# A change to a kernel

A Trainium2 kernel in raw Bass. Each change is traced through the code before it is run; then its result is given, and at the end why.

## The inputs

The reference program's inputs, by name, type and shape:

~~~text
L0_attn_x: float32 [1, 2048, 128]
L0_attn_Wq: float32 [16, 128]
L0_attn_bq: float32 [16]
L0_attn_Wk: float32 [16, 128]
L0_attn_bk: float32 [16]
L0_attn_Wv: float32 [128, 128]
L0_attn_bv: float32 [128]
L0_attn_gamma: float32 [1]
L0_ffn_gate_w: float32 [128, 64]
L0_ffn_gate_bias: float32 [64]
L0_ffn_all_gate_proj: float32 [64, 128, 96]
L0_ffn_all_up_proj: float32 [64, 128, 96]
L0_ffn_all_down_proj: float32 [64, 96, 128]
L0_ffn_sh_gate: float32 [128, 192]
L0_ffn_sh_up: float32 [128, 192]
L0_ffn_sh_down: float32 [192, 128]
L1_attn_W_off: float32 [128, 64]
L1_attn_b_off: float32 [64]
L1_attn_W_attn: float32 [128, 32]
L1_attn_b_attn: float32 [32]
L1_attn_W_out: float32 [128, 128]
L1_attn_b_out: float32 [128]
L1_ffn_gate_w: float32 [8, 128]
L1_ffn_gate_up_proj: float32 [8, 1024, 128]
L1_ffn_down_proj: float32 [8, 128, 512]
~~~

## The kernel

This version passes the check below. Parts that the changes do not touch are left out, as marked.

~~~python
import math
from contextlib import ExitStack
import concourse.bass as bass
import numpy as np
from concourse import mybir
P = 128
T = 2048
NT = T // P
BANK = 512
CH = 512
NC = T // CH
H = 8
DQK, DV = 2, 16
G = 2
HG = H // G
KROWS = 9 * DQK
KSC = KROWS + 3
EPS = 1e-5
E0, TOP0, SCALE0 = 64, 6, 2.5
E1, TOP1 = 8, 2
HP, PT = 32, 4
H0, SH = 96, 192
TILES0 = (T * TOP0 + E0 * (P - 1)) // P
PAIRS0 = (TILES0 + 1) // 2
BLOCKS0 = E0 * T // P
NXP = 6
NYP = 4
I1 = 512
XW = P + 1 + 2 * E1
TILES1 = (T * TOP1 + E1 * (P - 1)) // P
NXG = 8
F32_COLS = [("ident", P), ("ksel", 2), ("qsel", 2), ("bval", 1), ("aval", 1), ("pmask", 2), ("selx", P), ("amask", 8),
            ("bdmask", 64), ("vx", P), ("vy", P), ("ones", P), ("selw", 2 * P), ("k16", NT), ("tri", E1 * E1), ("tileno", TILES1), ("own", TILES1), ("tok", NT + 1), ("base0", E0), ("jno", 2)]
BF_COLS = [("identb", P), ("ud", P), ("selb", 4 * P), ("sela", 2 * P), ("before", P), ("onesb", P)]
def columns(cols):
    at, out = 0, {}
    for name, n in cols:
        out[name] = (at, at + n)
        at += n
    return out, at
FC, NF = columns(F32_COLS)
BC, NB = columns(BF_COLS)
def constants():
    c = {}
    p = np.arange(P)
    c["ident"] = c["identb"] = np.eye(P)
    row = p % 32
    k_part = np.where(row < KROWS, row % 3, 0)
    q_part = np.where(row < KROWS, row % 9 // 3, 0)
    c["ksel"] = -np.stack([k_part >= 1, k_part >= 2], 1).astype(float)
    c["qsel"] = -np.stack([q_part >= 1, q_part >= 2], 1).astype(float)
    c["bval"] = (p % 16)[:, None]
    c["aval"] = (p % 8)[:, None]
    c["pmask"] = p[:, None] // 32 % 2 == np.arange(2)[None, :]
    c["selx"] = p[:, None] % 16 == p[None, :] % 16
    c["amask"] = p[:, None] // 16 == np.arange(8)[None, :]
    c["bdmask"] = np.repeat(p[:, None] // 16 == np.arange(8)[None, :], 8, axis=1)
    angle = 2 * np.pi * p / P
    u = np.stack([np.cos(angle), np.sin(angle)], 1).astype(np.float32)
    u = ((u.view(np.uint32) + 0x8000) & 0xFFFF0000).astype(np.uint32).view(np.float32).astype(np.float64)
    ud = np.zeros((P, P))
    for h in range(HG):
        for d in range(DQK):
            for j in range(3):
                ud[32 * h + 9 * d + j] = u[:, d]
    c["ud"] = ud
    nxt = (p + 1) % P
    inv = np.linalg.inv(np.stack([u, u[nxt]], 1))
    for name, d in (("vx", 0), ("vy", 1)):
        m = np.zeros((P, P))
        m[p, p] = inv[:, d, 0]
        m[nxt, p] = inv[:, d, 1]
        c[name] = m
    c["ones"] = np.ones((P, P))
    selw, sela, selb = np.zeros((P, 2, P)), np.zeros((P, 2, P)), np.zeros((P, 4, P))
    for m in range(2):
        selw[64 + 16 * m + p // 8, m, p] = 1
        sela[32 + 16 * m + p // 8, m, p] = 1
    for k in range(4):
        selb[8 * k + p // 16, k, p] = 1
    c["selw"], c["sela"], c["selb"] = selw.reshape(P, -1), sela.reshape(P, -1), selb.reshape(P, -1)
    c["k16"] = np.tile(P * np.arange(NT), (P, 1))
    c["tri"] = np.tile(np.tril(np.ones((E1, E1))).reshape(1, -1), (P, 1))
    c["tileno"] = np.tile(np.arange(TILES1), (P, 1))
    c["own"] = P * np.arange(TILES1)[None, :] + p[:, None] + 1
    c["tok"] = P * np.arange(NT + 1)[None, :] + p[:, None]
    c["base0"] = np.tile(T * np.arange(E0) + 1, (P, 1))
    c["jno"] = p[:, None] + P * np.arange(2)[None, :]
    c["before"] = p[:, None] < p[None, :]
    c["onesb"] = np.ones((P, P))
    return np.concatenate([np.asarray(c[n], np.float32) for n, _ in F32_COLS + BF_COLS], 1)
def build(nc, a, out):
    f32, bf16, f32r, i32 = mybir.dt.float32, mybir.dt.bfloat16, mybir.dt.float32r, mybir.dt.int32
    ALU, ACT, AX = mybir.AluOpType, mybir.ActivationFunctionType, mybir.AxisListType
    ds = bass.ds
    zeros_dram = nc.dram_tensor("zeros_scratch", (4, P, P), f32, kind="Internal").ap()
    slots0_dram = nc.dram_tensor("slots0_scratch", (BLOCKS0 + 1, P, P), f32, kind="Internal").ap()
    y0_dram = nc.dram_tensor("y0_scratch", (2 * PAIRS0, P, P), f32, kind="Internal").ap()
    slots_dram = nc.dram_tensor("slots_scratch", (TILES1 * P, XW), f32, kind="Internal").ap()
    sums_dram = [nc.dram_tensor(f"sums_scratch{i}", (T + P, P), f32, kind="Internal").ap() for i in range(2)]
    ctx = ExitStack()
    with ctx:
        def sb(name, shape, dt=f32, stack=ctx):
            return stack.enter_context(nc.sbuf_tensor(name, shape, dt))
        sems = {}
        def sem(name):
            if name not in sems:
                sems[name] = ctx.enter_context(nc.semaphore(name))
            return sems[name]
        CF = sb("CF", [P, NF])
        CB = sb("CB", [P, NB], bf16)
        X = sb("X", [P, NT, P])
        XN = sb("XN", [P, NT, XW])
        XT = sb("XT", [P, T])
        TQ = sb("TQ", [P, CH])
        stats = sb("stats", [P, NT, 6])
        moments = sb("moments", [P, NT, 2])
        rstd = sb("rstd", [P, NT])
        half = sb("half", [P, NT])
        gam = sb("gam", [P, 1])
        gw0 = sb("gw0", [P, E0])
        gb0 = sb("gb0", [P, E0])
        wshg = sb("wshg", [P, 2 * SH])
        wshd = sb("wshd", [H0, 2, P])
        wol = sb("wol", [P, 2 * HP])
        bol = sb("bol", [P, 2 * HP])
        wout = sb("wout", [P, P])
        boutb = sb("boutb", [P, P])
        gw1 = sb("gw1", [P, E1])
        padrow = sb("padrow", [P, XW])
        sc = sb("sc", [P, NT, E0])
        keyed = sb("keyed", [P, NT, E0])
        bs = sb("bs", [P, 4, E0])
        left = sb("left", [P, 4, E0])
        chosen = sb("chosen", [P, NT, E0], bf16)
        earlier = sb("earlier", [P, E0], bf16)
        pairsum = sb("pairsum", [P, 2, E0], bf16)
        top8 = sb("top8", [P, 4, 8])
        tops = sb("tops", [P, NT, 8])
        slot0 = sb("slot0", [P, NT, TOP0], i32)
        slotc = sb("slotc", [P, NT, TOP0], i32)
        og = sb("og", [P, 16])
        PS = ctx.enter_context(nc.psum_tensor("PS", [P, 8 * BANK], f32))
        def cf(name, lo=0, hi=None):
            s, e = FC[name]
            return CF[:, s + lo:(s + hi if hi else e)]
        def cb(name, lo=0, hi=None):
            s, e = BC[name]
            return CB[:, s + lo:(s + hi if hi else e)]
        def bank(b, n=1):
            return PS[:, b * BANK:(b + n) * BANK]
        pre = ExitStack()
        F = [sb(f"F{i}", [P, T], f32, pre) for i in range(4)]
        TB = [sb(f"TB{i}", [P, T], bf16, pre) for i in range(3)]
        KS = [sb(f"KS{g}", [P, T], bf16, pre) for g in range(G)]
# ... lines 156 to 159 left out
        VV = sb("VV", [P, G * P], bf16, pre)
        mparts = sb("mparts", [P, 3, NT * H], bf16, pre)
        MR = sb("MR", [P, G, NT, P], bf16, pre)
# ... lines 163 to 171 left out
        PB = [sb(f"PB{i}", [P, HG, CH], f32, att) for i in range(3)]
        QS = [sb(f"QS{g}", [P, T], bf16, att) for g in range(G)]
        QM = [sb(f"QM{g}", [P, T], bf16, att) for g in range(G)]
        KP = [[sb(f"KP{g}{hp}", [P, T], bf16, att) for hp in range(2)] for g in range(G)]
        VS = sb("VS", [P, NT, H, 32], f32, att)
        OT = [sb(f"OT{g}", [P, CH], f32, att) for g in range(G)]
# ... lines 178 to 180 left out
        XP = [sb(f"XP{i}", [P, 2, P], f32, experts) for i in range(NXP)]
        XQ = [sb(f"XQ{i}", [P, 2 * P], f32, experts) for i in range(2)]
        WQ = [sb(f"WQ{i}", [P, 2 * H0], f32, experts) for i in range(4)]
        SP2 = [sb(f"SP{i}", [H0, CH], f32, experts) for i in range(2)]
        HP2 = [sb(f"HP{i}", [H0, CH], f32, experts) for i in range(2)]
        YP = [sb(f"YP{i}", [P, 2, P], f32, experts) for i in range(NYP)]
        tcol = sb("tcol", [P, 5, 2], f32, experts)
        table = sb("table", [1, 2 * 2 * P], i32, experts)
        delta = sb("delta", [P, E0], f32, experts)
# ... lines 190 to 196 left out
        GB = sb("GB", [P, NT, TOP0, P], f32, home)
        gap = ExitStack()
        sb("unused0", [P, 4096], f32, gap)
        eqb = sb("eqb", [P, 4, TOP0, E0], f32, gap)
        wtok = sb("wtok", [P, NT, TOP0], f32, gap)
        gap.close()
        home.close()
        low = ExitStack()
        sb("unused1", [P, 27088], f32, low)
        W1D = sb("W1D", [P, E1, I1 // P, P], f32, low)
        W1GU = sb("W1GU", [P, E1, 2 * I1], f32, low)
        low.close()
        lk = ExitStack()
        OL = sb("OL", [P, NT, 2 * HP], f32, lk)
        TS = sb("TS", [P, NT, 3 * HP], f32, lk)
        ix = [sb(f"ix{i}", [P, NT, HP], f32, lk) for i in range(4)]
        iint = sb("iint", [P, NT, HP], mybir.dt.int32, lk)
        lmax = sb("lmax", [P, NT, 8], f32, lk)
        TI = sb("TI", [2 * HP, T], bf16, lk)
        TW = sb("TW", [3 * HP, T], f32, lk)
        OH = [sb(f"OH{i}", [P, T], f32, lk) for i in range(2)]
        WE = sb("WE", [P, T], f32, lk)
        AW = sb("AW", [P, T], f32, lk)
        PR = [sb(f"PR{i}", [P, T], f32, lk) for i in range(2)]
        dx = sb("dx", [P, 8], f32, lk)
        BD = sb("BD", [P, 2, P], f32, lk)
        cw = sb("cw", [P, P], f32, lk)
        lk.close()
        sparse = ExitStack()
        pr1 = sb("pr1", [P, NT, E1], f32, sparse)
        key1 = sb("key1", [P, NT, E1], f32, sparse)
        mask1 = sb("mask1", [P, NT, E1], f32, sparse)
        MB = sb("MB", [P, NT + 1, E1], bf16, sparse)
        top1 = sb("top1", [P, NT, 8], f32, sparse)
        rsum1 = sb("rsum1", [P, NT], f32, sparse)
        passed = sb("passed", [P, E1, NT], f32, sparse)
        prod = sb("prod", [P, E1, E1], f32, sparse)
        ntile = sb("ntile", [P, E1], f32, sparse)
        upto = sb("upto", [P, E1], f32, sparse)
        base = sb("base", [P, E1], f32, sparse)
        over = sb("over", [1, TILES1, E1], f32, sparse)
        eidf = sb("eidf", [1, TILES1], f32, sparse)
        eid = sb("eid", [1, TILES1], i32, sparse)
        slot = sb("slot", [P, NT, TOP1], i32, sparse)
        XG = [sb(f"XG{i}", [P, XW], f32, sparse) for i in range(NXG)]
        XTT = [sb(f"XTT{i}", [P, P], f32, sparse) for i in range(2)]
        WB = [sb(f"WB{i}", [P, 2 * I1], f32, sparse) for i in range(2)]
        SG = [sb(f"SG{i}", [P, I1], f32, sparse) for i in range(2)]
        HT = [sb(f"HT{i}", [P, I1], f32, sparse) for i in range(2)]
        YO = [sb(f"YO{i}", [P, P], f32, sparse) for i in range(4)]
        hits = sb("hits", [P, 2, E1], f32, sparse)
        wslot = sb("wslot", [P, 4], f32, sparse)
        BS = sb("BS", [P, NT, P], f32, sparse)
        sparse.close()
        block = ctx.enter_context(nc.Block())
        ROUNDS = [(c, g) for c in range(NC) for g in range(G)]
        PER_ROUND = 2 * NT
        N_PAIRS = len(ROUNDS) * PER_ROUND
        def pair_of(u):
            rnd, r = divmod(u, PER_ROUND)
            c, g = ROUNDS[rnd]
            return rnd, c, g, r // 2, r % 2
        def pair_banks(u):
            return bank(2 * (u % 3), 2)
        @block.sync
        def _(sp):
            def load(dst, src, name="loaded"):
                sp.dma_start(dst, src).then_inc(sem(name), 16)
            load(X[:, :, :], a["x"].rearrange("(t p) c -> p t c", p=P), "x_loaded")
            load(CF[:, :], a["consts"][:, 0:NF], "cf_loaded")
            load(F[3][:, 0:NB], a["consts"][:, NF:NF + NB], "cb_loaded")
            load(wqk[:, :, :], a["wqk"], "qkv_loaded")
            load(bqk[:, :], a["bqk"], "qkv_loaded")
            load(wvt[:, :], a["wvt"], "qkv_loaded")
            load(bvb[:, :], a["bv"].partition_broadcast(P), "qkv_loaded")
            load(gam[:, :], a["gamma"].partition_broadcast(P), "rest_loaded")
            load(gw0[:, :], a["gw0"], "rest_loaded")
            load(gb0[:, :], a["gb0"].partition_broadcast(P), "rest_loaded")
            load(wol[:, :], a["wol"], "rest_loaded")
            load(bol[:, :], a["bol"].partition_broadcast(P), "rest_loaded")
            load(wout[:, :], a["wout"], "rest_loaded")
            load(boutb[:, :], a["bout"].partition_broadcast(P), "rest_loaded")
            load(gw1[:, :], a["gw1"], "rest_loaded")
            load(wshg[:, :], a["wshg"], "rest_loaded")
            load(wshd[:, :, :], a["wshd"], "rest_loaded")
            def rows_cleared(c):
                span = slots0_dram[0:BLOCKS0].rearrange("(e b) p d -> e b (p d)", e=E0)[:, 4 * c:4 * c + 4, :]
                sp.dma_start(span.rearrange("e b x -> e (b x)"),
                             zeros_dram.rearrange("b p d -> (b p d)").unsqueeze(0).to_broadcast([E0, 4 * P * P])).then_inc(
                                 sem(f"cleared{c}"), 16)
            sp.wait_ge(sem("pad_ready"), 2)
            sp.dma_start(zeros_dram.rearrange("b p d -> p b d"),
                         padrow[:, 0:P].unsqueeze(1).to_broadcast([P, 4, P])).then_inc(sem("zeros_ready"), 16)
            sp.wait_ge(sem("zeros_ready"), 16)
            rows_cleared(0)
            rows_cleared(1)
            sp.wait_ge(sem("mrows_psum"), G)
            sp.wait_ge(sem("kp_ready"), 2 * G)
            load(W0GU[:, :, :], a["w0gu"], "w0gu_loaded")
            rows_cleared(2)
            rows_cleared(3)
            sp.dma_start(slots0_dram[BLOCKS0], zeros_dram[0]).then_inc(sem("cleared3"), 16)
            sp.dma_start(slots_dram.rearrange("(j p) c -> p j c", p=P),
                         padrow[:, :].unsqueeze(1).to_broadcast([P, TILES1, XW])).then_inc(sem("padded"), 16)
            sp.dma_start(sums_dram[1].rearrange("(t p) c -> p t c", p=P),
                         padrow[:, 0:P].unsqueeze(1).to_broadcast([P, NT + 1, P])).then_inc(sem("padded"), 16)
            sp.dma_start(sums_dram[0][T:T + P, :], padrow[:, 0:P]).then_inc(sem("padded"), 16)
            sp.wait_ge(sem("values_done"), N_PAIRS)
            sp.wait_ge(sem("o_psum"), 2 * NC)
            load(W0D[:, :, :], a["w0d"], "w0d_loaded")
            def pair_in(i):
                if i >= NXP:
                    sp.wait_ge(sem("pair_turned"), i - NXP + 1)
                for k in range(2):
                    block = sp.value_load(table[0:1, 2 * P + 2 * i + k:2 * P + 2 * i + k + 1], min_val=0, max_val=BLOCKS0)
                    sp.dma_start(XP[i % NXP][:, k, :], slots0_dram[ds(block, 1)].squeeze(0)).then_inc(
                        sem(f"xp_loaded{i % NXP}"), 16)
            sp.wait_ge(sem("table_ready"), 1)
            sp.wait_ge(sem("scattered0"), 16 * NT * TOP0)
            for i in range(NXP):
                pair_in(i)
            load(W1GU[:, :, :], a["w1gu"], "w1_loaded")
            load(W1D[:, :, :, :], a["w1d"], "w1_loaded")
            for i in range(NXP, PAIRS0):
                pair_in(i)
            sp.wait_ge(sem("x_lookup"), 1)
            sp.dma_start(sums_dram[0][0:T, :].rearrange("(t p) c -> p t c", p=P), X[:, :, :]).then_inc(sem("x_kept"), 16)
            sp.wait_ge(sem("dispatched"), 16 * NT * TOP1)
            for j in range(TILES1):
                if j >= NXG:
                    sp.wait_ge(sem(f"summed{j % 2}"), 16 * ((j - NXG) // 2 + 1))
                sp.dma_start(XG[j % NXG][:, :], slots_dram[j * P:(j + 1) * P, :]).then_inc(sem(f"xg_loaded{j % NXG}"), 16)
            for i in range(2):
                sp.wait_ge(sem(f"summed{i}"), 16 * ((TILES1 + 1 - i) // 2))
            for q in range(NC):
                rows = slice(q * CH, (q + 1) * CH)
                for i, dst in ((0, X), (1, BS)):
                    sp.dma_start(dst[:, 4 * q:4 * q + 4, :], sums_dram[i][rows, :].rearrange("(t p) c -> p t c", p=P)
                                 ).then_inc(sem(f"sums_back{q}"), 16)
            for q in range(NC):
                sp.wait_ge(sem("x_final"), q + 1)
                sp.dma_start(out[q * CH:(q + 1) * CH, :].rearrange("(t p) c -> p t c", p=P),
                             X[:, 4 * q:4 * q + 4, :]).then_inc(sem("stored"), 16)
            sp.wait_ge(sem("stored"), 16 * NC)
        @block.tensor
        def _(pe):
            mm = nc.tensor.matmul
            ident = cf("ident")
            def transpose_norm(l):
                for q in range(NC):
                    pe.wait_ge(sem("xn_ready"), NC * l + q + 1)
                    for t in range(4 * q, 4 * q + 4):
                        last = nc.tensor.transpose(PS[:, t * P:(t + 1) * P], XN[:, t, 0:P], ident)
                    last.then_inc(sem("xt_psum"), 1)
            pe.wait_ge(sem("cf_loaded"), 16)
            transpose_norm(0)
            pe.wait_ge(sem("xt_ready"), NC)
            pe.wait_ge(sem("qkv_loaded"), 64)
            for i in range(4):
                if i >= 2:
                    pe.wait_ge(sem("f_ready"), i - 1)
                for c in range(NC):
                    last = mm(bank(4 * ((i + 1) % 2) + c), wqk[:, i, :], XT[:, c * CH:(c + 1) * CH], start=True, stop=True)
                last.then_inc(sem("proj_done"), 1)
            pe.wait_ge(sem("f_ready"), 3)
            for t in range(NT):
                last = mm(PS[:, 4 * BANK + t * P:4 * BANK + (t + 1) * P], XT[:, t * P:(t + 1) * P], wvt[:, :], start=True, stop=True)
            last.then_inc(sem("v_psum"), 1)
            pe.wait_ge(sem("cb_ready"), 1)
            for h in range(H):
                g, j = divmod(h, HG)
                if j == 0:
                    pe.wait_ge(sem("split_ready"), g + 1)
                if h == 0:
                    pe.wait_ge(sem("f_ready"), 4)
                elif h == 1:
                    pe.wait_ge(sem("v_ready"), 1)
                else:
                    pe.wait_ge(sem("extent_ready"), h - 1)
                r = slice(32 * j, 32 * j + KROWS)
                for c in range(NC):
                    last = mm(bank(4 * (h % 2) + c), cb("ud")[r, :], KS[g][r, c * CH:(c + 1) * CH], start=True, stop=True)
                last.then_inc(sem("extent_psum"), 1)
            pe.wait_ge(sem("hxy_ready"), 1)
            for g in range(G):
                mm(PS[:, g * P:(g + 1) * P], hxy[:, g, 0, :], cf("vx"), start=True, stop=False)
                last = mm(PS[:, g * P:(g + 1) * P], hxy[:, g, 1, :], cf("vy"), start=False, stop=True)
            last.then_inc(sem("corners_psum"), 1)
            pe.wait_ge(sem("corners_ready"), 1)
            for tp in range(NT // 2):
                if tp >= 2:
                    pe.wait_ge(sem("bound_ready"), tp - 1)
                for tt in range(2):
                    for g in range(G):
                        for j in range(HG):
                            r = slice(32 * j, 32 * j + KROWS)
                            t = 2 * tp + tt
                            at = (4 * (tp % 2) + j) * BANK + (2 * g + tt) * P
                            last = mm(PS[:, at:at + P], QS[g][r, t * P:(t + 1) * P], VV[r, g * P:(g + 1) * P], start=True, stop=True)
                last.then_inc(sem("bound_psum"), 1)
            pe.wait_ge(sem("mr_ready"), 1)
            for g in range(G):
                for t in range(NT):
                    last = mm(PS[:, 4 * g * BANK + t * P:4 * g * BANK + (t + 1) * P], MR[:, g, t, :], cb("identb"), start=True, stop=True)
                last.then_inc(sem("mrows_psum"), 1)
            pe.wait_ge(sem("q_final"), G)
            pe.wait_ge(sem("kp_ready"), 2 * G)
            def scores(u):
                rnd, c, g, n, hp = pair_of(u)
                if u >= 3:
                    pe.wait_ge(sem("exp_done"), u - 2)
                for k in range(2):
                    r = slice(64 * k, 64 * k + 64)
                    last = mm(bank(2 * (u % 3) + k), KP[g][hp][r, n * P:(n + 1) * P], QS[g][r, c * CH:(c + 1) * CH],
                              start=True, stop=True)
                last.then_inc(sem("scores_done"), 1)
            def shifted(u):
                rnd, c, g, n, hp = pair_of(u)
                pe.wait_ge(sem("relu_done"), u + 1)
                for k in range(2):
                    r = slice(64 * k, 64 * k + 64)
                    last = mm(bank(2 * (u % 3) + k), KP[g][hp][r, n * P:(n + 1) * P], QM[g][r, c * CH:(c + 1) * CH],
                              start=False, stop=True, skip_group_check=True)
                last.then_inc(sem("logits_done"), 1)
            def values(u):
                rnd, c, g, n, part = pair_of(u)
                if n == 0 and part == 0 and rnd >= 2:
                    pe.wait_ge(sem("sums_taken"), rnd - 1)
                    if g == 1:
                        pe.wait_ge(sem("gates0_out"), c)
                    elif c >= 2:
                        pe.wait_ge(sem("counts0_out"), c - 1)
                pe.wait_ge(sem("exp_done"), u - part + 2)
                q = slice(part * CH // 2, (part + 1) * CH // 2)
                at = (6 + rnd % 2) * BANK
                for j in range(HG):
                    last = mm(PS[32 * j:32 * j + 32, at + q.start:at + q.stop], VS[:, n, g * HG + j, :],
                              PB[u // 2 % 3][:, 2 * (j % 2) + j // 2, q], start=(n == 0 and part == 0), stop=(n == NT - 1),
                              skip_group_check=True)
                last.then_inc(sem("values_done"), 1)
            def sums_turned(q, part, b):
                if part == 0:
                    pe.wait_ge(sem("sums_taken"), 2 * q + 2)
                else:
                    pe.wait_ge(sem("o_taken"), 2 * q + 1)
                for tt in range(2):
                    for g in range(G):
                        x = slice((2 * part + tt) * P, (2 * part + tt + 1) * P)
                        last = nc.tensor.transpose(PS[:, b * BANK + (2 * tt + g) * P:b * BANK + (2 * tt + g + 1) * P],
                                                   OT[g][:, x], ident)
                last.then_inc(sem("o_psum"), 1)
            def rows_turned(q, b):
                pe.wait_ge(sem("o_taken"), 2 * q + 2)
                pe.wait_ge(sem("xn_ready"), NC + q + 1)
                for i in range(4):
                    last = nc.tensor.transpose(PS[:, b * BANK + i * P:b * BANK + (i + 1) * P], XN[:, 4 * q + i, 0:P], ident)
                last.then_inc(sem("xt_psum"), 1)
            def gates0(q, b):
                pe.wait_ge(sem("xt_ready"), NC + q + 1)
                for i in range(4):
                    last = mm(PS[:, b * BANK + i * E0:b * BANK + (i + 1) * E0], XT[:, (4 * q + i) * P:(4 * q + i + 1) * P],
                              gw0[:, :], start=True, stop=True)
                last.then_inc(sem("gates0_psum"), 1)
# ... lines 460 to 495 left out
            def router(l, w, n):
                pe.wait_ge(sem("xt_ready"), NC * (2 * l + 2))
                for t in range(NT):
                    last = mm(PS[:, 4 * BANK + t * n:4 * BANK + (t + 1) * n], XT[:, t * P:(t + 1) * P], w, start=True, stop=True)
                last.then_inc(sem(f"router_psum{l}"), 1)
# ... lines 501 to 510 left out
            def shared(q):
                x = slice(q * CH, (q + 1) * CH)
                for i in range(2):
                    u = 2 * q + i
                    if u >= 2:
                        pe.wait_ge(sem("shared_hidden"), u - 1)
                    for k, name in ((0, "shared_gate"), (1, "shared_up")):
                        mm(PS[0:H0, (4 + 2 * k + i) * BANK:(5 + 2 * k + i) * BANK], wshg[:, k * SH + i * H0:k * SH + (i + 1) * H0],
                           XT[:, x], start=True, stop=True).then_inc(sem(name), 1)
            def shared_down(q):
                pe.wait_ge(sem("shared_hidden"), 2 * q + 2)
                if q >= 2:
                    pe.wait_ge(sem("shared_added"), q - 1)
                for t in range(4):
                    o = PS[:, (q % 2) * BANK + t * P:(q % 2) * BANK + (t + 1) * P]
                    for i in range(2):
                        last = mm(o, HP2[i][:, t * P:(t + 1) * P], wshd[:, i, :], start=(i == 0), stop=(i == 1))
                last.then_inc(sem("shared_down"), 1)
# ... lines 529 to 538 left out
            def pair_turned(i):
                pe.wait_ge(sem(f"xp_loaded{i % NXP}"), 32 * (i // NXP + 1))
                if i >= 2:
                    pe.wait_ge(sem("xq_ready"), i - 1)
                for k in range(2):
                    last = nc.tensor.transpose(PS[:, (i % 2) * BANK + k * P:(i % 2) * BANK + (k + 1) * P], XP[i % NXP][:, k, :], ident)
                last.then_inc(sem("pair_turned"), 1)
            def pair_gates(i):
# ... lines 547 to 558 left out
            def pair_experts(i):
                return [pe.value_load(table[0:1, 2 * i + k:2 * i + k + 1], min_val=0, max_val=E0 - 1) for k in range(2)]
            def pair_down(i, experts):
                pe.wait_ge(sem("pair_hidden"), i + 1)
                if i >= 2:
                    pe.wait_ge(sem("yp_ready"), i - 1)
                for k in range(2):
                    last = mm(PS[:, (6 + i % 2) * BANK + k * P:(6 + i % 2) * BANK + (k + 1) * P], HP2[i % 2][:, k * P:(k + 1) * P],
                              W0D[:, ds(experts[k], 1), :].squeeze(1), start=True, stop=True)
                last.then_inc(sem("pair_down"), 1)
# ... lines 569 to 573 left out
            pair_gates(0)
            for i in range(PAIRS0):
                experts = pair_experts(i)
                if i + 1 < PAIRS0:
                    pair_gates(i + 1)
                if i + 2 < PAIRS0:
                    pair_turned(i + 2)
                pair_down(i, experts)
# ... lines 582 to 618 left out
                o = PS[:, 4 * BANK + t * P:4 * BANK + (t + 1) * P]
                mm(o, PR[0][:, t * P:(t + 1) * P], cw[:, :], start=True, stop=False)
                last = mm(o, PR[1][:, t * P:(t + 1) * P], cw[:, :], start=False, stop=True)
                if t % 4 == 3:
                    last.then_inc(sem("lookup_psum"), 1)
            transpose_norm(3)
            router(1, gw1[:, :], E1)
            counts = PS[:, 5 * BANK:5 * BANK + (NT + 1) * E1]
            pe.wait_ge(sem("chosen"), 1)
            mm(counts, cb("before"), MB[:, :, :].rearrange("p t e -> p (t e)"), start=True, stop=False, skip_group_check=True)
            for t in range(NT):
                last = mm(counts[:, (t + 1) * E1:].rearrange("p (t e) -> p t e", e=E1), cb("onesb"),
                          MB[:, t, :].unsqueeze(1).to_broadcast([P, NT - t, E1]), start=False, stop=(t == NT - 1),
                          skip_group_check=True)
            last.then_inc(sem("counted"), 1)
            def slots_turned(j):
                pe.wait_ge(sem(f"xg_loaded{j % NXG}"), 16 * (j // NXG + 1))
                if j >= 2:
                    pe.wait_ge(sem("turned_out"), j - 1)
                nc.tensor.transpose(PS[:, (j % 2) * BANK:(j % 2) * BANK + P], XG[j % NXG][:, 0:P], ident).then_inc(sem("turned"), 1)
            def gate_up(j):
                pe.wait_ge(sem("turned_out"), j + 1)
                pe.wait_ge(sem("w_placed"), j + 1)
                if j >= 2:
                    pe.wait_ge(sem("hidden_done"), j - 1)
                for i, name in ((0, "gate_done"), (1, "up_done")):
                    at = (2 + 2 * (j % 2) + i) * BANK
                    for k in range(I1 // P):
                        w = slice(i * I1 + k * P, i * I1 + (k + 1) * P)
                        last = mm(PS[:, at + k * P:at + (k + 1) * P], WB[j % 2][:, w], XTT[j % 2][:, :], start=True, stop=True)
                    last.then_inc(sem(name), 1)
            def down1(j, expert):
                pe.wait_ge(sem("hidden_done"), j + 1)
                if j >= 2:
                    pe.wait_ge(sem("y_taken"), j - 1)
                o = PS[:, (6 + j % 2) * BANK:(6 + j % 2) * BANK + P]
                for k in range(I1 // P):
                    last = mm(o, HT[j % 2][:, k * P:(k + 1) * P], W1D[:, ds(expert, 1), k, :].squeeze(1),
                              start=(k == 0), stop=(k == I1 // P - 1))
                last.then_inc(sem("y_done"), 1)
            pe.wait_ge(sem("w1_loaded"), 32)
            pe.wait_ge(sem("experts_known"), 1)
            slots_turned(0)
            slots_turned(1)
            gate_up(0)
            for j in range(TILES1):
                expert = pe.value_load(eid[0:1, j:j + 1], min_val=0, max_val=E1 - 1)
                if j + 1 < TILES1:
                    gate_up(j + 1)
                if j + 2 < TILES1:
                    slots_turned(j + 2)
                down1(j, expert)
        @block.scalar
        def _(act):
            A = nc.scalar.activation
            def norm_out(l):
                for q in range(NC):
                    act.wait_ge(sem("xt_psum"), NC * l + q + 1)
                    nc.scalar.copy(XT[:, q * CH:(q + 1) * CH], bank(q)).then_inc(sem("xt_ready"), 1)
            norm_out(0)
            for i in range(4):
                for step in range(2):
                    if step == 0:
                        act.wait_ge(sem("f_ready"), i + 1)
                        if i >= 3:
                            act.wait_ge(sem("split_ready"), i - 2)
                    else:
                        act.wait_ge(sem("rest1_ready"), i + 1)
                    nc.scalar.copy(TB[i % 3][:, :], F[i][:, :]).then_inc(sem("part_ready"), 1)
            for g in range(G):
                act.wait_ge(sem("split_ready"), g + 1)
                for hp in range(2):
                    A(KP[g][hp][:, :], KS[g][:, :], ACT.Copy, scale=cf("pmask", hp, hp + 1)).then_inc(sem("kp_ready"), 1)
            def sums_out(rnd):
                c, g = ROUNDS[rnd]
                act.wait_ge(sem("values_done"), (rnd + 1) * PER_ROUND)
                if c >= 1:
                    act.wait_ge(sem("o_psum"), 2 * c)
                nc.scalar.copy(OT[g][:, :], bank(6 + rnd % 2)).then_inc(sem("sums_taken"), 1)
            def rows_out(q, b):
                act.wait_ge(sem("xt_psum"), NC + q + 1)
                nc.scalar.copy(XT[:, q * CH:(q + 1) * CH], bank(b)).then_inc(sem("xt_ready"), 1)
            def gates0_out(q, b):
                act.wait_ge(sem("gates0_psum"), q + 1)
                A(sc[:, 4 * q:4 * q + 4, :], PS[:, b * BANK:b * BANK + 4 * E0].rearrange("p (t e) -> p t e", e=E0), ACT.Exp,
                  scale=-1.0).then_inc(sem("gates0_out"), 1)
            for u in range(N_PAIRS):
                rnd, c, g, n, hp = pair_of(u)
                act.wait_ge(sem("logits_done"), u + 1)
                if u >= 6 and hp == 0:
                    act.wait_ge(sem("values_done"), u - 4)
                A(PB[u // 2 % 3][:, 2 * hp:2 * hp + 2, :], pair_banks(u).rearrange("p (j q) -> p j q", j=2),
                  ACT.Exp).then_inc(sem("exp_done"), 1)
                if rnd >= 1 and n == 2 and hp == 0:
                    sums_out(rnd - 1)
                if c >= 1 and g == 0:
                    r = u % PER_ROUND
                    if r == 21:
                        rows_out(c - 1, 7)
                    if r == 25:
                        gates0_out(c - 1, 7)
            sums_out(len(ROUNDS) - 1)
            rows_out(NC - 1, 0)
            gates0_out(NC - 1, 1)
            for u in range(2 * NC):
                act.wait_ge(sem("shared_gate"), u + 1)
                if u >= 2:
                    act.wait_ge(sem("shared_hidden"), u - 1)
                A(SP2[u % 2][:, :], PS[0:H0, (4 + u % 2) * BANK:(5 + u % 2) * BANK], ACT.Silu).then_inc(sem("shared_silu"), 1)
            def pair_out(i):
                act.wait_ge(sem("pair_down"), i + 1)
                if i >= NYP:
                    act.wait_ge(sem(f"yp_kept{i % NYP}"), 16 * (i // NYP))
                nc.scalar.copy(YP[i % NYP][:, :, :], PS[:, (6 + i % 2) * BANK:(6 + i % 2) * BANK + 2 * P].rearrange(
                    "p (k d) -> p k d", d=P)).then_inc(sem("yp_ready"), 1)
            def pair_kept(i):
                act.wait_ge(sem("yp_ready"), i + 1)
                act.dma_start(y0_dram[2 * i:2 * i + 2].rearrange("k p d -> p k d"), YP[i % NYP][:, :, :]).then_inc(
                    sem(f"yp_kept{i % NYP}"), 16)
            for i in range(PAIRS0):
                act.wait_ge(sem("pair_gates"), i + 1)
                if i >= 2:
                    act.wait_ge(sem("pair_hidden"), i - 1)
                A(SP2[i % 2][:, 0:2 * P], PS[0:H0, (2 + i % 2) * BANK:(2 + i % 2) * BANK + 2 * P], ACT.Silu).then_inc(
                    sem("pair_silu"), 1)
                if i >= 2:
                    pair_kept(i - 2)
                if i >= 1:
                    pair_out(i - 1)
            pair_out(PAIRS0 - 1)
            pair_kept(PAIRS0 - 2)
            pair_kept(PAIRS0 - 1)
            norm_out(2)
            act.wait_ge(sem("logits_ready"), 1)
            A(TS[:, :, 64:96], TS[:, :, 64:96], ACT.Exp).then_inc(sem("exps_ready"), 1)
            act.wait_ge(sem("ts_psum"), 1)
            nc.scalar.copy(TI[:, :], PS[0:64, 0:T]).then_inc(sem("ti_ready"), 1)
            nc.scalar.copy(TW[64:96, :], PS[64:96, 0:T]).then_inc(sem("ti_ready"), 1)
            for m, f in ((0, 3), (1, 8)):
                act.wait_ge(sem("expand_psum"), f)
                if m == 1:
                    act.wait_ge(sem("expanded_dve"), 3)
                nc.scalar.copy(WE[:, :], bank(4 if (f - 1) % 2 == 0 else 0, 4)).then_inc(sem("expanded_act"), 1)
            norm_out(3)
            act.wait_ge(sem("router1_ready"), 1)
            A(pr1[:, :, :], pr1[:, :, :], ACT.Exp).then_inc(sem("scores1_ready"), 1)
            def weights_placed(j):
                expert = act.value_load(eid[0:1, j:j + 1], min_val=0, max_val=E1 - 1)
                if j >= 2:
                    act.wait_ge(sem("up_done"), j - 1)
                nc.scalar.copy(WB[j % 2][:, :], W1GU[:, ds(expert, 1), :].squeeze(1)).then_inc(sem("w_placed"), 1)
            act.wait_ge(sem("w1_loaded"), 32)
            act.wait_ge(sem("experts_known"), 1)
            weights_placed(0)
            weights_placed(1)
            for j in range(TILES1):
                act.wait_ge(sem("gate_done"), j + 1)
                if j >= 2:
                    act.wait_ge(sem("hidden_done"), j - 1)
                A(SG[j % 2][:, :], bank(2 + 2 * (j % 2)), ACT.Silu).then_inc(sem("gate_silu"), 1)
                if j + 2 < TILES1:
                    weights_placed(j + 2)
        @block.gpsimd
        def _(pool):
            gp = nc.gpsimd
            def norm_scale(n):
                pool.wait_ge(sem("moments_ready"), n + 1)
                gp.tensor_scalar(rstd[:, :], moments[:, :, 1], EPS, None, ALU.add).then_inc(sem("var_ready"), 1)
                pool.wait_ge(sem("var_ready"), n + 1)
                gp.tensor_tensor(rstd[:, :], rstd[:, :], half[:, :], ALU.pow).then_inc(sem("rstd_ready"), 1)
            gp.memset(half[:, :], -0.5).then_inc(sem("pool_zero"), 1)
            gp.memset(padrow[:, :], 0.0).then_inc(sem("pad_ready"), 1)
            gp.memset(earlier[:, :], 0.0).then_inc(sem("earlier_ready"), 1)
            gp.memset(VS[:, :, :, 16:32], 0.0).then_inc(sem("pool_zero"), 1)
            gp.memset(hxy[:, :, :, :], 0.0).then_inc(sem("pool_zero"), 1)
            gp.memset(MR[:, :, :, :], 0.0).then_inc(sem("pool_zero"), 1)
            pool.wait_ge(sem("pool_zero"), 2)
            gp.memset(VS[:, :, :, 16:17], 1.0).then_inc(sem("pool_zero"), 1)
            norm_scale(0)
            pool.wait_ge(sem("xn_ready"), NC)
            gp.tensor_tensor(X[:, :, :], X[:, :, :], XN[:, :, 0:P], ALU.add).then_inc(sem("x_doubled"), 1)
            def chunk_norm(q):
                t = slice(4 * q, 4 * q + 4)
                pool.wait_ge(sem("moments_chunk"), q + 1)
                gp.tensor_scalar(rstd[:, t], moments[:, t, 1], EPS, None, ALU.add).then_inc(sem("var_chunk"), 1)
                pool.wait_ge(sem("var_chunk"), q + 1)
                gp.tensor_tensor(rstd[:, t], rstd[:, t], half[:, t], ALU.pow).then_inc(sem("rstd_chunk"), 1)
                pool.wait_ge(sem("rstd_chunk"), q + 1)
                for i in range(4 * q, 4 * q + 4):
                    last = gp.tensor_scalar(XN[:, i, 0:P], X[:, i, :], moments[:, i, 0:1], rstd[:, i:i + 1], ALU.subtract, ALU.mult)
                last.then_inc(sem("xn_ready"), 1)
            def chunk_route(q):
                t = slice(4 * q, 4 * q + 4)
                pool.wait_ge(sem("scores0_ready"), q + 1)
                gp.tensor_tensor(bs[:, :, :], sc[:, t, :], gb0[:, :].unsqueeze(1).to_broadcast([P, 4, E0]), ALU.add).then_inc(
                    sem("keys0_ready"), 1)
                pool.wait_ge(sem("counts0_psum"), q + 1)
                gp.tensor_tensor(pairsum[:, :, :], chosen[:, 4 * q:4 * q + 2, :], chosen[:, 4 * q + 2:4 * q + 4, :], ALU.add).then_inc(
                    sem("earlier_step"), 1)
                pool.wait_ge(sem("earlier_step"), 3 * q + 1)
                gp.tensor_tensor(pairsum[:, 0, :], pairsum[:, 0, :], pairsum[:, 1, :], ALU.add).then_inc(sem("earlier_step"), 1)
                pool.wait_ge(sem("earlier_step"), 3 * q + 2)
                if q == NC - 1:
                    pool.wait_ge(sem("totals0"), 1)
                gp.tensor_tensor(earlier[:, :], earlier[:, :], pairsum[:, 0, :], ALU.add).then_inc(sem("earlier_ready"), 1)
                pool.wait_ge(sem("earlier_ready"), q + 2)
                gp.memset(pairsum[:, 0, 0:1], 0.0).then_inc(sem("earlier_step"), 1)
            def chunk_scatter(q):
                pool.wait_ge(sem(f"cleared{q}"), 32 if q == NC - 1 else 16)
                pool.wait_ge(sem("slots0_ready"), q + 1)
                for t in range(4 * q, 4 * q + 4):
                    for k in range(TOP0):
                        gp.indirect_dma_start(slots0_dram.rearrange("b p d -> (b p) d"),
                                              bass.IndirectOffsetOnAxis(ap=slot0[:, t, k:k + 1], axis=0), XN[:, t, 0:P],
                                              None).then_inc(sem("scattered0"), 16)
            pool.wait_ge(sem("rest_loaded"), 16 * 10)
            for q in range(NC):
                for part in range(2):
                    t = slice(4 * q + 2 * part, 4 * q + 2 * part + 2)
                    pool.wait_ge(sem("o_taken"), 2 * q + part + 1)
                    gp.tensor_tensor(X[:, t, :], X[:, t, :], TQ[:, part * 2 * P:(part + 1) * 2 * P].rearrange("p (t c) -> p t c", c=P),
                                     ALU.add).then_inc(sem("x_attended"), 1)
                chunk_norm(q)
                chunk_route(q)
                chunk_scatter(q)
            pool.wait_ge(sem("w0gu_loaded"), 16)
            pool.wait_ge(sem("table_ready"), 1)
            for j in range(2 * PAIRS0):
                expert = pool.value_load(table[0:1, j:j + 1], min_val=0, max_val=E0 - 1)
                if j >= 4:
                    pool.wait_ge(sem("pair_gates"), j // 2 - 1)
                gp.tensor_copy(WQ[j % 4][:, :], W0GU[:, ds(expert, 1), :].squeeze(1)).then_inc(sem("wq_ready"), 1)
            for i in range(NYP):
                pool.wait_ge(sem(f"yp_kept{i}"), 16 * ((PAIRS0 + NYP - 1 - i) // NYP))
            pool.wait_ge(sem("pair_gates"), PAIRS0)
            pool.wait_ge(sem("slotc_ready"), 1)
            for t in range(NT):
                for k in range(TOP0):
                    gp.indirect_dma_start(GB[:, t, k, :], None, y0_dram.rearrange("b p d -> (b p) d"),
                                          bass.IndirectOffsetOnAxis(ap=slotc[:, t, k:k + 1], axis=0)).then_inc(
                                              sem(f"gathered{t // 4}"), 16)
            norm_scale(1)
            pool.wait_ge(sem("xn_ready"), 3 * NC)
            gp.tensor_tensor(X[:, :, :], X[:, :, :], boutb[:, :].unsqueeze(1).to_broadcast([P, NT, P]),
                             ALU.add).then_inc(sem("x_doubled"), 1)
            norm_scale(2)
            pool.wait_ge(sem("padded"), 48)
# ... lines 866 to 879 left out
        def _(dve):
            v = nc.vector
            TS_, TT, STT = v.tensor_scalar, v.tensor_tensor, v.scalar_tensor_tensor
            own_steps = 0
            def after(ins, name, n):
                ins.then_inc(sem(name), 1)
                dve.wait_ge(sem(name), n)
            def step(ins):
                nonlocal own_steps
                own_steps += 1
                ins.then_inc(sem("dve_step"), 1)
                dve.wait_ge(sem("dve_step"), own_steps)
            def norm(n):
                for t in range(NT):
                    last = v.bn_stats(stats[:, t, :], X[:, t, :])
                step(last)
                for t in range(NT):
                    last = v.bn_aggr(moments[:, t, :], stats[:, t, :])
                after(last, "moments_ready", n + 1)
                dve.wait_ge(sem("rstd_ready"), n + 1)
                for t in range(NT):
                    last = TS_(XN[:, t, 0:P], X[:, t, :], moments[:, t, 0:1], rstd[:, t:t + 1], ALU.subtract, ALU.mult)
                    if t % 4 == 3:
                        last.then_inc(sem("xn_ready"), 1)
# ... lines 904 to 922 left out
            def split(i):
                sel = cf("ksel") if i < 2 else cf("qsel")
                dve.wait_ge(sem("part_ready"), 2 * i + 1)
                STT(F[i][:, :], TB[i % 3][:, :], sel[:, 0:1], F[i][:, :], ALU.mult, ALU.add).then_inc(sem("rest1_ready"), 1)
                dve.wait_ge(sem("part_ready"), 2 * i + 2)
                STT(targets[i][:, :], TB[i % 3][:, :], sel[:, 1:2], F[i][:, :], ALU.mult, ALU.add).then_inc(sem("split_ready"), 1)
# ... lines 929 to 968 left out
            def sums_scaled(q, part, b):
                dve.wait_ge(sem("o_psum"), 2 * q + part + 1)
                if part == 0 and q >= 1:
                    dve.wait_ge(sem("x_attended"), 2 * q)
                o = bank(b).rearrange("p (a b) -> p a b", b=32)
                step(v.reciprocal(og[:, :], o[:, :, DV]))
                STT(TQ[:, part * 2 * P:(part + 1) * 2 * P].rearrange("p (a b) -> p a b", b=DV), o[:, :, 0:DV], gam[:, 0:1],
                    og[:, :].unsqueeze(2).to_broadcast([P, 16, DV]), ALU.mult, ALU.mult).then_inc(sem("o_taken"), 1)
            def chunk_stats(q):
                dve.wait_ge(sem("x_attended"), 2 * q + 2)
                for t in range(4 * q, 4 * q + 4):
                    last = v.bn_stats(stats[:, t, :], X[:, t, :])
                step(last)
                for t in range(4 * q, 4 * q + 4):
                    last = v.bn_aggr(moments[:, t, :], stats[:, t, :])
                last.then_inc(sem("moments_chunk"), 1)
            def chunk_scores(q):
                t = slice(4 * q, 4 * q + 4)
                dve.wait_ge(sem("gates0_out"), q + 1)
                step(TS_(sc[:, t, :], sc[:, t, :], 3e38, 1.0, ALU.min, ALU.add))
                v.reciprocal(sc[:, t, :], sc[:, t, :]).then_inc(sem("scores0_ready"), 1)
            def chunk_choose(q):
                dve.wait_ge(sem("keys0_ready"), q + 1)
                for i in range(4):
                    last = v.max(top8[:, i, :], bs[:, i, :])
                step(last)
                step(v.memset(top8[:, :, TOP0:8], -3e38))
                for i in range(4):
                    last = v.match_replace(left[:, i, :], top8[:, i, :], bs[:, i, :], -1e30)
                step(last)
                TT(chosen[:, 4 * q:4 * q + 4, :], left[:, :, :], bs[:, :, :], ALU.not_equal).then_inc(sem("chosen0"), 1)
            def chunk_slots(q, b):
                t = slice(4 * q, 4 * q + 4)
                dve.wait_ge(sem("counts0_psum"), q + 1)
                TT(keyed[:, t, :], PS[:, b * BANK:b * BANK + 4 * E0].rearrange("p (t e) -> p t e", e=E0),
                   cf("base0").unsqueeze(1).to_broadcast([P, 4, E0]), ALU.add).then_inc(sem("counts0_out"), 1)
                dve.wait_ge(sem("counts0_out"), q + 1)
                step(TT(keyed[:, t, :], keyed[:, t, :], chosen[:, t, :], ALU.mult))
                for i in range(4 * q, 4 * q + 4):
                    last = v.max(tops[:, i, :], keyed[:, i, :])
                step(last)
                TS_(slot0[:, t, :], tops[:, t, 0:TOP0], -1.0, None, ALU.add).then_inc(sem("slots0_ready"), 1)
# ... lines 1011 to 1065 left out
            def shared_added(q):
                dve.wait_ge(sem("shared_down"), q + 1)
                TT(X[:, 4 * q:4 * q + 4, :], X[:, 4 * q:4 * q + 4, :], bank(q % 2).rearrange("p (t c) -> p t c", c=P),
                   ALU.add).then_inc(sem("shared_added"), 1)
# ... lines 1070 to 1078 left out
            def pair_turned_out(i):
                dve.wait_ge(sem("pair_turned"), i + 1)
                if i >= 2:
                    dve.wait_ge(sem("pair_gates"), i - 1)
                v.tensor_copy(XQ[i % 2][:, :], PS[:, (i % 2) * BANK:(i % 2) * BANK + 2 * P]).then_inc(sem("xq_ready"), 1)
            pair_turned_out(0)
            pair_turned_out(1)
            for i in range(PAIRS0):
                dve.wait_ge(sem("pair_silu"), i + 1)
                if i >= 2:
                    dve.wait_ge(sem("pair_down"), i - 1)
                TT(HP2[i % 2][:, 0:2 * P], PS[0:H0, (4 + i % 2) * BANK:(4 + i % 2) * BANK + 2 * P], SP2[i % 2][:, 0:2 * P],
                   ALU.mult).then_inc(sem("pair_hidden"), 1)
                if i + 2 < PAIRS0:
                    pair_turned_out(i + 2)
            step(TT(sc[:, :, :], sc[:, :, :], chosen[:, :, :], ALU.mult))
# ... lines 1095 to 1098 left out
            step(TT(sc[:, :, :], sc[:, :, :], rsum0[:, :].unsqueeze(2).to_broadcast([P, NT, E0]), ALU.mult))
            dve.wait_ge(sem("pair_down"), PAIRS0)
            for q in range(NC):
                t = slice(4 * q, 4 * q + 4)
# ... lines 1103 to 1223 left out
            def turned_out(j):
                dve.wait_ge(sem("turned"), j + 1)
                if j >= 2:
                    dve.wait_ge(sem("up_done"), j - 1)
                v.tensor_copy(XTT[j % 2][:, :], PS[:, (j % 2) * BANK:(j % 2) * BANK + P]).then_inc(sem("turned_out"), 1)
            def y_out(j):
                dve.wait_ge(sem("y_done"), j + 1)
                if j >= 4:
                    dve.wait_ge(sem(f"summed{j % 2}"), 16 * ((j - 4) // 2 + 1))
                TS_(YO[j % 4][:, :], PS[:, (6 + j % 2) * BANK:(6 + j % 2) * BANK + P], wslot[:, j % 4:j % 4 + 1], None,
                    ALU.mult).then_inc(sem("y_taken"), 1)
# ... lines 1235 to 1258 left out
_OUT_SHAPE = (1, T, P)
# ... lines 1260 to 1286 left out
def kernel(**inputs):
    import concourse.bacc as bacc
    from concourse.bass_utils import run_bass_kernel_spmd as run
    nc = bacc.Bacc("TRN2", target_bir_lowering=False, num_devices=1)
    arrays, args = {}, {}
    for name, v in _layout(inputs).items():
        arrays[f"in_{name}"] = v
        args[name] = nc.dram_tensor(f"in_{name}", v.shape, mybir.dt.float32, kind="ExternalInput").ap()
    out = nc.dram_tensor("out_0", (T, P), mybir.dt.float32, kind="ExternalOutput").ap()
    build(nc, args, out)
    r = run(nc, [arrays], core_ids=[0])
    return r.results[0]["out_0"].reshape(_OUT_SHAPE)
~~~

## The check

Each version is built for the chip and then run in the instruction-level simulator with its race detector on. The run must end, and the outputs must be finite and agree with the reference within bounds. A version can fail by a data race, a semaphore race, a deadlock, NaN or inf, wrong values, a read of memory that it has not written, or a refusal by the build. The simulator fills memory that was never written with NaN and refuses most reads of bytes that still belong to an earlier tile.

## Change 1, to the kernel above

~~~diff
--- before.py
+++ after.py
@@ -24,7 +24,7 @@
 PAIRS0 = (TILES0 + 1) // 2
 BLOCKS0 = E0 * T // P
 NXP = 6
-NYP = 4
+NYP = 6
 I1 = 512
 XW = P + 1 + 2 * E1
 TILES1 = (T * TOP1 + E1 * (P - 1)) // P
@@ -311,14 +311,20 @@
                     block = sp.value_load(table[0:1, 2 * P + 2 * i + k:2 * P + 2 * i + k + 1], min_val=0, max_val=BLOCKS0)
                     sp.dma_start(XP[i % NXP][:, k, :], slots0_dram[ds(block, 1)].squeeze(0)).then_inc(
                         sem(f"xp_loaded{i % NXP}"), 16)
+            def pair_out(i):
+                sp.wait_ge(sem("yp_ready"), i + 1)
+                sp.dma_start(y0_dram[2 * i:2 * i + 2].rearrange("k p d -> p k d"), YP[i % NYP][:, :, :]).then_inc(
+                    sem(f"yp_kept{i % NYP}"), 16)
             sp.wait_ge(sem("table_ready"), 1)
             sp.wait_ge(sem("scattered0"), 16 * NT * TOP0)
             for i in range(NXP):
                 pair_in(i)
             load(W1GU[:, :, :], a["w1gu"], "w1_loaded")
             load(W1D[:, :, :, :], a["w1d"], "w1_loaded")
-            for i in range(NXP, PAIRS0):
-                pair_in(i)
+            for i in range(PAIRS0):
+                if i + NXP < PAIRS0:
+                    pair_in(i + NXP)
+                pair_out(i)
             sp.wait_ge(sem("x_lookup"), 1)
             sp.dma_start(sums_dram[0][0:T, :].rearrange("(t p) c -> p t c", p=P), X[:, :, :]).then_inc(sem("x_kept"), 16)
             sp.wait_ge(sem("dispatched"), 16 * NT * TOP1)
@@ -731,23 +737,15 @@
                     act.wait_ge(sem(f"yp_kept{i % NYP}"), 16 * (i // NYP))
                 nc.scalar.copy(YP[i % NYP][:, :, :], PS[:, (6 + i % 2) * BANK:(6 + i % 2) * BANK + 2 * P].rearrange(
                     "p (k d) -> p k d", d=P)).then_inc(sem("yp_ready"), 1)
-            def pair_kept(i):
-                act.wait_ge(sem("yp_ready"), i + 1)
-                act.dma_start(y0_dram[2 * i:2 * i + 2].rearrange("k p d -> p k d"), YP[i % NYP][:, :, :]).then_inc(
-                    sem(f"yp_kept{i % NYP}"), 16)
             for i in range(PAIRS0):
                 act.wait_ge(sem("pair_gates"), i + 1)
                 if i >= 2:
                     act.wait_ge(sem("pair_hidden"), i - 1)
                 A(SP2[i % 2][:, 0:2 * P], PS[0:H0, (2 + i % 2) * BANK:(2 + i % 2) * BANK + 2 * P], ACT.Silu).then_inc(
                     sem("pair_silu"), 1)
-                if i >= 2:
-                    pair_kept(i - 2)
                 if i >= 1:
                     pair_out(i - 1)
             pair_out(PAIRS0 - 1)
-            pair_kept(PAIRS0 - 2)
-            pair_kept(PAIRS0 - 1)
             norm_out(2)
             act.wait_ge(sem("logits_ready"), 1)
             A(TS[:, :, 64:96], TS[:, :, 64:96], ACT.Exp).then_inc(sem("exps_ready"), 1)
~~~

### Trace

1. The diff, hunk by hunk.
 - `NYP` 4 -> 6: two more `YP` tiles `[P, 2, P]` f32, modulus of `YP[i % NYP]`, and names `yp_kept0..5`.
 - SP gains `pair_out(i)`: waits `yp_ready`, stores `YP` to `y0_dram`, increments `yp_kept{i % NYP}`.
 - SP loop: `range(NXP, PAIRS0)` becomes `range(PAIRS0)` with `pair_in(i + NXP)`, then `pair_out(i)`.
 - ScalarE loses `pair_kept`, its wait on `yp_ready`, and its three call sites.

2. Counts. `TILES0` = (12288 + 8128) // 128 = 159, so `PAIRS0` = 80. `pair_in` covers 0..5 before the W1 loads, then 6..79 in trips 0..73; trips 74..79 only store. Every pair is loaded once and stored once, and `y0_dram` rows 2i, 2i+1 are the same as before.

3. Can SP and the other engines stall each other? Trip 0: `pair_in(6)` needs `pair_turned` >= 1, which needs only pair 0. `pair_out(0)` needs `yp_ready` >= 1, hence `pair_down(0)`. PE issues `pair_turned(2)` before that, and pair 2 is loaded. Trip 40: `pair_in(46)` needs `pair_turned` >= 41; `pair_out(40)` needs `pair_down(40)`, which stands behind `pair_turned(42)`, loaded long before. Last trip: `pair_out(79)` needs `yp_ready` 80, from ScalarE's tail `pair_out(PAIRS0 - 1)`. No cycle.

4. Is a `YP` slot reused too soon? ScalarE at i = 6 waits `yp_kept0` >= 16, the store of pair 0; at i = 79 it waits `yp_kept1` >= 16 * 13 = 208, after 13 stores (1, 7, ..., 73). The next store on that name, pair 79, needs the copy itself. One increment stream is in flight per name, so the DMA semaphore rule holds. The store's data come after `yp_ready` >= i + 1, attached to the copy.

5. Does the gather wait on all stores? Pool waits `16 * ((PAIRS0 + NYP - 1 - i) // NYP)`: i = 0 gives 85 // 6 = 14 (0..78), i = 1 gives 84 // 6 = 14 (1..79), i = 2 gives 83 // 6 = 13 (2..74), i = 5 gives 80 // 6 = 13. All match. The removed ScalarE wait guarded only its own DMA; later ScalarE work does not read `YP`. SP's `x_lookup` wait now stands behind 80 stores, which the Pool gather needed anyway.

6. Space. Growth is 2 * 1024 = 2048 B per partition. Tensors are placed with stacks that close, and `unused1` (27088 * 4 = 108352 B) puts `W1D` at a fixed distance above the persistent tensors. Question: do the larger `experts` tensors up to `delta` still end below it? The permanent tensors, in bytes:
 - `CF` 1217 columns 4868, `CB` 2560, `X` 8192, `XN` 16*145*4 = 9280, `XT` 8192, `TQ` 2048: 35140.
 - `stats`..`gam` 644, `gw0`+`gb0` 512, `wshg` 1536, `wshd` 1024, `wol`+`bol` 512, `wout`+`boutb` 1024, `gw1` 32, `padrow` 580: 41004.
 - `sc`+`keyed` 8192, `bs`+`left` 2048, `chosen` 2048, `earlier` 128, `pairsum` 256, `top8` 128, `tops` 512, `slot0`+`slotc` 768, `og` 64: 55148.
 `W1D` is 16384 and `W1GU` 32768, so `low` ends at 55148 + 108352 + 49152 = 212652. The SBUF page of the Trainium skill gives about 208 KiB usable, 212992: W1 sits at the very top.

7. The expert phase. `W0GU` is copied as 192 f32 columns per expert into `WQ`, so 64 * 192 * 4 = 49152; `W0D` is 64 * 128 * 4 = 32768. Their declarations are left out, but the reads and the non-casting SP loads fix these sizes. `experts` before, up to `delta`: `XP` 6144, `XQ` 2048, `WQ` 3072, `SP2` 4096, `HP2` 4096, `YP` 4096, `tcol` 40, `table` 2048, `delta` 256 = 25896. With W0, and without padding, `delta` ends at 107816, against 108352: 536 B to spare. After: `delta` ends at 109864, which is 1512 B past the start of `W1D`.

8. Could a different placement, in the omitted lines, avoid this? These sets are needed together: persistent 55148, W0 81920, `experts` up to `delta` about 27944, W1 49152 = about 214164, above about 212,800 by about 1,300 B. `W1D` cannot move, as `unused1` is unchanged. With W0 directly above the permanent set, the excess falls into `W1D`. The build does not see an overlap: `low` opens after the earlier stacks have closed and reuses addresses legally, and the `experts` top itself is far below the limit.

9. Which bytes collide? Relative to the permanent top, and without padding: `YP` ends at 107520, `tcol` at 107560, `table` spans 107560..109608, `delta` 109608..109864. `W1D` begins at 108352, so `table` words from (108352 - 107560) / 4 = 198 on lie under it in partition 0. SP reads words `2 * P + 2 * i + k`: for `pair_in(6)` words 268 and 269, at relative 108632. The load `load(W1D[:, :, :, :], a["w1d"], "w1_loaded")` is issued just before trip 0, and no wait on `w1_loaded` stands between it and `value_load`. The DMA page says issue is not completion. DMA write and register read are unordered.

10. Was that read safe before? `table` then began 2048 B lower, 105512..107560, clear of 108352. So the fault is new. Besides the race, weight bits read as a block number would exceed `BLOCKS0`, if the write lands first.

11. Weighing: semaphore counts, order of waits and slot reuse all close. The shifted `table` under `W1D` is an unordered write and read on every schedule, and is met at the first `pair_in` after the W1 loads. Out-of-range block numbers or wrong values would be the later consequence. The remaining uncertainty is the omitted declarations. A data race is forecast.

Verdict before the run: it fails with a data race (chance of passing: 8 in 100).

### Result

The version failed with a data race.

~~~text
RaceCondition: Single-core race (core 0)
WRITE(W1D) without proper synchronization with prior op READ(delta) which is DVE instruction #500, but this WRITE is only synchronized with DVE instructions through #499. The current op is SDMA packets on HWDGE queue of SP (qSPDynamicHW) engines 0,1,2,3,4,5,6,7,8,9,10,11,12,13,14,15 (#41 on engine 0).
Prior Instruction I-18432 : DVE TensorScalarPtr out=[dt.float32@keyed_set:[[1024, 128], [1, 1024]]] in=[dt.float32@keyed_set:[[1024, 128], [1, 1024]], 1, dt.float32@delta_set:[[64, 128], [0, 16], [1, 64]]] op0=AluOpType.add reverse0=False op1=AluOpType.add reverse1=False apply_transpose=False is_tensor_scalar_addr=False is_scalar_tensor_tensor=True is_tensor_tensor_scan=False negate_second_output=False  update:S[dve_step]++1
Current Instruction I-257 :  SP DMACopy out=[dt.float32@W1D_set:[[4096, 128], [1, 4096]]] in=[dt.float32@in_w1d_set:[[4096, 128], [1, 4096]]] queue=qSPDynamicHW mode=Copy oob_is_err=True cce_op=AluOpType.bypass single_packet=False ant_dge_precooked=True  update:S[w1_loaded]+=16
~~~

## Trying a fix

Steps 6 to 9 found this overlap. The message names `delta`, not `table`: DVE #500 reads it while `W1D` arrives on the SP queue (#41 on engine 0), ordered only through #499. `NYP = 6` adds 2048 B against about 536 B between the end of `delta` and `W1D`; `NYP = 4` restores that gap.

~~~diff
--- before.py
+++ after.py
@@ -25,5 +25,5 @@
 BLOCKS0 = E0 * T // P
 NXP = 6
-NYP = 6
+NYP = 4
 I1 = 512
 XW = P + 1 + 2 * E1
~~~

With four `YP` tiles `delta` ends at about 107816, below 108352, and every tensor returns to the address that passed. The stores stay on SP. ScalarE's copy of pair i waits for the store of pair i - 4, which needs only `pair_turned` up to i - 3 and `yp_ready` i - 3, so no cycle forms. Each `yp_kept` name receives 20 stores, as Pool expects. A fault of the moved stores, hidden until now, is the remaining risk and looks small. Chance of passing: 93 in 100.

The patched version passed the check.

The run confirms that four `YP` tiles cure the race and that the stores on SP pass with four; it was made in the simulator, not on a chip. The patch gives up the deeper store ring. Six `YP` tiles with `NXP = 4` would also keep the total of `experts`, untried. The 536 B and the end of `delta` at 107816 rest on left-out W0 declarations and on no padding.

## Why change 1 failed

The rule is the checker's: a write must be ordered after an earlier read of the same bytes. SP's waits on `table_ready` and `scattered0` do not order the W1D load after the add of `delta` to `keyed`. Before the change that missing order did no harm, because the two shared no byte.

A chip would be harmed: the bytes are physically shared. An early DMA write could spoil `delta`. Once the load lands it also overwrites `table` from about word 198 on, where SP reads words 268 and up for the later blocks (not run).

The trace in hindsight. The forecast of a data race was right. Step 7 decided it, by adding up 107816 before and 109864 after against 108352.

Step 11 is false in "met at the first `pair_in` after the W1 loads": the race is met at the W1D load itself, against DVE's earlier read of `delta`. Step 9 itself had placed `delta` at 109608..109864, yet it followed only `table`; that pair likely exists but the message does not name it.

Steps 7 and 8 rest on left-out W0 declarations and on no padding; the message confirms that `delta` and `W1D` overlap. The counts for six in steps 4 and 5 were not put to a passing run.

To carry over. When a buffer count grows in a kernel whose stacks reuse addresses behind fixed `unused` spacers, add up the bytes to the next live tensor, and test the grown tensor and each one declared after it against unordered accesses to the bytes they now cover.
